# A change to a kernel

A Trainium2 kernel in raw Bass. Each change is traced through the code before it is run; then its result is given, and at the end why.

## The inputs

From the reference program:

~~~python
kernel_name = 'mk_dlrm_tower_d1_rec_r8_ce2d71'
~~~

The reference program's inputs, by name, type and shape:

~~~text
dense_ctx: float32 [512, 16]
ids: int32 [512, 27]
tbl_0: float32 [1000, 128]
tbl_1: float32 [125000, 128]
tbl_2: float32 [1250, 128]
tbl_3: float32 [1250, 128]
tbl_4: float32 [1250, 128]
tbl_5: float32 [12500, 128]
tbl_6: float32 [1000, 128]
tbl_7: float32 [1000, 128]
tbl_8: float32 [12500, 128]
tbl_9: float32 [12500, 128]
tbl_10: float32 [1000, 128]
tbl_11: float32 [12500, 128]
tbl_12: float32 [12500, 128]
tbl_13: float32 [1000, 128]
tbl_14: float32 [1000, 128]
tbl_15: float32 [12500, 128]
tbl_16: float32 [1250, 128]
tbl_17: float32 [1000, 128]
tbl_18: float32 [1250, 128]
tbl_19: float32 [12500, 128]
tbl_20: float32 [1250, 128]
tbl_21: float32 [12500, 128]
tbl_22: float32 [1250, 128]
tbl_23: float32 [1250, 128]
tbl_24: float32 [1250, 128]
tbl_25: float32 [1250, 128]
tbl_26: float32 [1250, 128]
W_top1: float32 [367, 512]
b_top1: float32 [512]
W_top2: float32 [512, 256]
b_top2: float32 [256]
W_top3: float32 [256, 1]
~~~

## The kernel

This version passes the check below.

~~~python
import concourse.bass as bass
from concourse import mybir
from contextlib import ExitStack
VOCAB = [1000, 125000, 1250, 1250, 1250, 12500, 1000, 1000, 12500, 12500, 1000, 12500, 12500, 1000, 1000,
         12500, 1250, 1000, 1250, 12500, 1250, 12500, 1250, 1250, 1250, 1250, 1250]
NF = len(VOCAB)
P = 128
BATCH = 512
BT = BATCH // P
FP = 32
S = 4
NG = P // S
JQ = 4
NC = (NF + JQ - 1) // JQ
JW = NC * JQ
IN = NF - 1
WIDE = (S - 1) * FP + IN
NI = [min(JQ * (c + 1) - 1, IN) for c in range(NC)]
ROW0 = [sum(NI[:c]) for c in range(NC + 1)]
ZR = ROW0[NC]
DENSE = 16
H1, H2 = 512, 256
M1, M2 = H1 // P, H2 // P
ONEHOT_ROWS = 1000
NO = 7
ONEHOT = [f for f in range(NF) if VOCAB[f] == ONEHOT_ROWS][:NO]
KT = 8
KP = ONEHOT_ROWS // KT
GATHER = [f for f in range(NF) if f not in ONEHOT]
NO0 = 7
ORDER = GATHER + ONEHOT[::-1]
NGA = [NF - NO0, NF - NO]
CH = 4
CHUNKS = [[list(range(a, min(a + CH, NGA[b // 2]))) for a in range(0, NGA[b // 2], CH)] for b in range(BT)]
CHUNK0 = [sum(len(CHUNKS[a]) for a in range(b)) for b in range(BT + 1)]
UNITS = [(0, t) for t in range(NO0)] + [(1, t) for t in range(NO)]
HALF = BATCH // 2
KG = 2
GROUPS = KT // KG
RING = 5
WARM = 13
AHEAD = 2
RAW = 3
SETS = 8
SQ = NG // SETS
EARLY = 1
FILL = {
    0: dict(first=(1, 1), second=(1, 1), layer1=(1, 1), layer2=(0, 1), layer3=(0, 1)),
    1: dict(first=(1, 1), second=(1, 1), layer1=(1, 1), layer2=(0, 1), layer3=(0, 1)),
    2: dict(first=(0, 1), second=(0, 1), layer1=(0, 1), layer2=(0, 1), layer3=(0, 1)),
    3: dict(first=(0, 0), second=(0, 0), layer1=(0, 0), layer2=(0, 0), layer3=(0, 0)),
}
def order():
    units = [("look_up", u, 0) for u in range(len(UNITS))]
    chunks = [[("rows", b, c) for c in range(len(CHUNKS[b]))] for b in range(BT)] + [[]]
    def take(queue, n):
        taken = queue[:n]
        del queue[:n]
        return taken
    out = take(units, 2)
    while len(units) > NO:
        out += take(units, 1) + take(chunks[0], 1)
    for _ in range(EARLY):
        out += take(units, 1) + take(chunks[0], 1)
    out += chunks[0]
    for b in range(BT):
        out += [("dots", b, h) for h in range(SETS)]
        for stage in ("first", "second", "layer1", "layer2", "layer3"):
            n_units, n_chunks = FILL[b][stage]
            out += take(units, n_units) + take(chunks[b + 1], n_chunks)
            out.append((stage, b, 0))
        if b == 1:
            out += units
        out += chunks[b + 1]
    return out
ORDER_OF_STAGES = order()
def compare_ahead(stages):
    units = [x for x in stages if x[0] == "look_up"]
    out = [units[0]]
    for x in stages:
        if x[0] != "look_up":
            out.append(x)
        elif x != units[-1]:
            out.append(units[units.index(x) + 1])
    return out
def tower(nc, tables, gather_ids, onehot_ids, constants, dense_t, w1, b1, w2, b2, w3, y):
    fp32, fp32r, fp16, i32 = mybir.dt.float32, mybir.dt.float32r, mybir.dt.float16, mybir.dt.int32
    ALU = mybir.AluOpType
    ACT = mybir.ActivationFunctionType
    with ExitStack() as ctx:
        def sb(name, shape, dt):
            return ctx.enter_context(nc.sbuf_tensor(name, shape, dt))
        def sem(name):
            return ctx.enter_context(nc.semaphore(name))
        ids_sb = sb("ids_sb", [P, BT, NF], i32)
        consts = sb("consts", [P, P + 1], fp32)
        ident, minus_row0 = consts[:, 0:P], consts[:, P:P + 1]
        warm = sb("warm", [P, BATCH], mybir.dt.bfloat16)
        w1_sb = sb("w1_sb", [P, JQ, H1], fp32)
        b1_sb = sb("b1_sb", [P, M1], fp32)
        w2_sb = sb("w2_sb", [P, M1, H2], fp32)
        b2_sb = sb("b2_sb", [P, M2], fp32)
        w3_sb = sb("w3_sb", [P, M2], fp32)
        rows = sb("rows", [P, 2, NGA[0], P], fp32)
        rowsT = sb("rowsT", [P, BATCH, FP], fp32)
        raw = sb("raw", [KP, RAW, KT * P], fp32)
        top = sb("top", [KP, NO, KT * P], fp32r)
        low = sb("low", [KP, NO, KT * P], fp32r)
        raw_ids = sb("raw_ids", [P, RAW, BATCH], i32)
        ids_wide = sb("ids_wide", [KP, NO, BATCH], fp16)
        hot = sb("hot", [KP, RING, KG, HALF], fp32r)
        dots = sb("dots", [WIDE, JW, NG], fp32)
        dotsQ = sb("dotsQ", [P, S, ZR], fp32)
        dotsT = sb("dotsT", [P, JQ, BATCH], fp32)
        h1 = sb("h1", [P, M1, P], fp32)
        h2 = sb("h2", [P, M2, P], fp32)
        y_sb = sb("y_sb", [1, BATCH], fp32)
        ps = ctx.enter_context(nc.psum_tensor("ps", [P, 8, 512], fp32))
        TR = [0, 1]
        DOT = [4, 5]
        Q0, Q1 = 6, 7
        FIRST = [(Q0, (0, 1, 2)), (Q1, (3, 4)), (DOT[0], (5,)), (DOT[1], (6,))]
        HID = [DOT[0], DOT[1], Q0, Q1]
        def acc(u):
            return ps[:, Q1 if u < NO0 and u % 2 else 2, 0:HALF]
        ids_in = sem("ids_in")
        consts_in = sem("consts_in")
        raw_ids_in = [sem(f"raw_ids_in{t}") for t in range(NO)]
        mlp_in = sem("mlp_in")
        raw_in = [sem(f"raw_in{t}") for t in range(NO)]
        rows_in = [[sem(f"rows_in{b}_{c}") for c in range(len(CHUNKS[b]))] for b in range(BT)]
        warm_ready = sem("warm_ready")
        pads_zero = sem("pads_zero")
        ids_stored = sem("ids_stored")
        top_ready = sem("top_ready")
        low_ready = sem("low_ready")
        hot_ready = sem("hot_ready")
        hot_used = sem("hot_used")
        acc_stored = sem("acc_stored")
        tr_ready = sem("tr_ready")
        tr_stored = sem("tr_stored")
        dots_ready = sem("dots_ready")
        dots_dve_stored = sem("dots_dve_stored")
        dots_act_stored = sem("dots_act_stored")
        q_ready = sem("q_ready")
        q_dve_stored = sem("q_dve_stored")
        q_act_stored = sem("q_act_stored")
        z_ready = sem("z_ready")
        z_dve_stored = sem("z_dve_stored")
        z_act_stored = sem("z_act_stored")
        h1_ready = sem("h1_ready")
        h1_dve_stored = sem("h1_dve_stored")
        h1_act_stored = sem("h1_act_stored")
        h2_ready = sem("h2_ready")
        h2_dve_stored = sem("h2_dve_stored")
        h2_act_stored = sem("h2_act_stored")
        y_ready = sem("y_ready")
        y_stored = sem("y_stored")
        y_out = sem("y_out")
        block = ctx.enter_context(nc.Block())
        @block.sync
        def _(sp):
            def load_ids(t):
                sp.dma_start(raw_ids[:, t % RAW, :], onehot_ids[t:t + 1, :].broadcast_to([P, BATCH])).then_inc(raw_ids_in[t], 16)
            def load_table(t):
                src = tables[ONEHOT[t]].rearrange("(p k) d -> p (k d)", k=KT)
                for a, b in ((0, 120), (120, KP)):
                    sp.dma_start(raw[a:b, t % RAW, :], src[a:b, :]).then_inc(raw_in[t], 16)
            sp.dma_start(ids_sb[:], gather_ids).then_inc(ids_in, 16)
            load_table(0)
            for t in range(1, NO):
                if t >= RAW:
                    sp.wait_ge(ids_stored, t - RAW + 1)
                load_ids(t)
                if t >= RAW:
                    sp.wait_ge(low_ready, t - RAW + 1)
                load_table(t)
            sp.wait_ge(acc_stored, NO0)
            for q in range(JQ):
                sp.dma_start(w1_sb[:, q, :], w1[:, q, :]).then_inc(mlp_in, 16)
            for dst, src in ((b1_sb[:], b1), (w2_sb[:], w2), (b2_sb[:], b2), (w3_sb[:], w3),
                             (dotsT[ZR:ZR + DENSE, 0, :], dense_t)):
                sp.dma_start(dst, src).then_inc(mlp_in, 16)
            sp.wait_ge(y_stored, BT)
            sp.dma_start(y, y_sb[:]).then_inc(y_out, 16)
            sp.wait_ge(y_out, 16)
        @block.gpsimd
        def _(pool):
            pool.wait_ge(ids_in, 16)
            for b in range(BT):
                for c, chunk in enumerate(CHUNKS[b]):
                    if b >= 2:
                        pool.wait_ge(tr_ready, CHUNK0[b - 2] + c + 1)
                    for n in chunk:
                        f = ORDER[n]
                        nc.gpsimd.indirect_dma_start(
                            out=rows[:, b % 2, n, :], out_offset=None, in_=tables[f],
                            in_offset=bass.IndirectOffsetOnAxis(ap=ids_sb[:, b, f:f + 1], axis=0),
                        ).then_inc(rows_in[b][c], 16)
        @block.tensor
        def _(pe):
            def keep_warm(n):
                for _ in range(n):
                    nc.tensor.matmul(ps[:, DOT[0], :], warm[:, 0:P], warm[:], start=True, stop=True)
            def look_up(u):
                half, t = UNITS[u]
                if half == 0 or t >= NO0:
                    pe.wait_ge(top_ready, t + 1)
                    pe.wait_ge(low_ready, t + 1)
                if u >= 2:
                    pe.wait_ge(acc_stored, u - 1 if u < NO0 else u)
                for k in range(KT):
                    i, n = divmod(u * KT + k, KG)
                    if n == 0:
                        pe.wait_ge(hot_ready, i + 1)
                    hot_k = hot[:, i % RING, n, :]
                    nc.tensor.matmul(acc(u), top[:, t, k * P:(k + 1) * P], hot_k, start=(k == 0), stop=False)
                    last = nc.tensor.matmul(acc(u), low[:, t, k * P:(k + 1) * P], hot_k, start=False,
                                            stop=(k == KT - 1))
                    if n == KG - 1:
                        last.then_inc(hot_used, 1)
            def transpose_rows(b, c):
                i = CHUNK0[b] + c
                if i == 0:
                    pe.wait_ge(consts_in, 16)
                pe.wait_ge(rows_in[b][c], 16 * len(CHUNKS[b][c]))
                if i >= 2:
                    pe.wait_ge(tr_stored, i - 1)
                for n, f in enumerate(CHUNKS[b][c]):
                    last = nc.tensor.transpose(ps[:, TR[i % 2], n * P:(n + 1) * P], rows[:, b % 2, f, :], ident)
                last.then_inc(tr_ready, 1)
            def multiply_rows(b, h):
                i = b * SETS + h
                if h == 0:
                    pe.wait_ge(pads_zero, b // 2 + 1)
                    pe.wait_ge(tr_stored, CHUNK0[b + 1])
                    pe.wait_ge(acc_stored, len(UNITS) if b >= 2 else NO0)
                if i >= 2:
                    pe.wait_ge(dots_dve_stored, i - 1)
                    pe.wait_ge(dots_act_stored, i - 1)
                for g in range(SQ):
                    at = b * P + (h * SQ + g) * S
                    four = rowsT[:, at:at + S, :]
                    out = ps[0:WIDE, DOT[i % 2], g * S * JW:(g + 1) * S * JW].rearrange("p (s j) -> p s j", s=S)
                    last = nc.tensor.matmul(out, four.rearrange("p s f -> p (s f)")[:, 0:WIDE], four[:, :, 0:JW],
                                            start=True, stop=True)
                last.then_inc(dots_ready, 1)
            def first_transposes(b):
                pe.wait_ge(dots_dve_stored, (b + 1) * SETS)
                pe.wait_ge(dots_act_stored, (b + 1) * SETS)
                if b:
                    pe.wait_ge(y_stored, b)
                for bank, sets in FIRST:
                    for n, c in enumerate(sets):
                        last = nc.tensor.transpose(ps[:, bank, n * P:n * P + WIDE],
                                                   dots[:, c * JQ:(c + 1) * JQ, :].rearrange("p q g -> p (q g)"),
                                                   ident[0:WIDE, 0:WIDE])
                    last.then_inc(q_ready, 1)
            def second_transposes(b):
                pe.wait_ge(q_dve_stored, b + 1)
                pe.wait_ge(q_act_stored, b + 1)
                for bank, pair in ((Q0, (0, 1)), (Q1, (2, 3))):
                    for n, s in enumerate(pair):
                        last = nc.tensor.transpose(ps[0:ZR, bank, n * P:(n + 1) * P], dotsQ[:, s, :], ident)
                    last.then_inc(z_ready, 1)
            def layer1(b):
                if b == 0:
                    pe.wait_ge(mlp_in, (JQ + 5) * 16)
                for m in range(M1):
                    for q in range(JQ):
                        if m == 0:
                            pe.wait_ge(z_dve_stored, JQ * b + q + 1)
                            pe.wait_ge(z_act_stored, JQ * b + q + 1)
                        k = ZR + DENSE if q == 0 else ZR
                        last = nc.tensor.matmul(ps[:, HID[m], 0:P], w1_sb[0:k, q, m * P:(m + 1) * P],
                                                dotsT[0:k, q, b * P:(b + 1) * P], start=(q == 0), stop=(q == JQ - 1))
                    last.then_inc(h1_ready, 1)
            def layer2(b):
                seen = 0
                for m, k in ((0, 0), (0, 1), (0, 2), (1, 0), (0, 3), (1, 1), (1, 2), (1, 3)):
                    if k == seen:
                        pe.wait_ge((h1_dve_stored, h1_act_stored)[k % 2], 2 * b + k // 2 + 1)
                        seen += 1
                    last = nc.tensor.matmul(ps[:, HID[m], 0:P], w2_sb[:, k, m * P:(m + 1) * P],
                                            h1[:, k, :], start=(k == 0), stop=(k == M1 - 1))
                    if k == M1 - 1:
                        last.then_inc(h2_ready, 1)
            def layer3(b):
                for k in range(M2):
                    pe.wait_ge((h2_dve_stored, h2_act_stored)[k], b + 1)
                    last = nc.tensor.matmul(ps[0:1, Q0, 0:P], w3_sb[:, k:k + 1], h2[:, k, :],
                                            start=(k == 0), stop=(k == M2 - 1))
                last.then_inc(y_ready, 1)
            pe.wait_ge(warm_ready, 1)
            keep_warm(WARM)
            for stage, b, n in ORDER_OF_STAGES:
                if stage == "look_up":
                    look_up(b)
                elif stage == "rows":
                    transpose_rows(b, n)
                elif stage == "dots":
                    multiply_rows(b, n)
                elif stage == "first":
                    first_transposes(b)
                elif stage == "second":
                    second_transposes(b)
                elif stage == "layer1":
                    layer1(b)
                elif stage == "layer2":
                    layer2(b)
                else:
                    layer3(b)
        def store_dots(copy, b, h, lanes):
            for s in lanes:
                part = slice(s * FP, min((s + 1) * FP, WIDE))
                src = ps[part, DOT[(b * SETS + h) % 2], 0:SQ * S * JW].rearrange(
                    "p (g s j) -> p j g s", g=SQ, s=S)[:, :, :, s]
                last = copy(dots[part, :, h * SQ:(h + 1) * SQ], src)
            return last
        def store_first(wait, copy, b, places):
            for place in places:
                bank, sets = FIRST[place]
                wait(q_ready, len(FIRST) * b + place + 1)
                for n, c in enumerate(sets):
                    src = ps[:, bank, n * P:(n + 1) * P].rearrange("p (s i) -> p s i", s=S)
                    last = copy(dotsQ[:, :, ROW0[c]:ROW0[c + 1]], src[:, :, 0:NI[c]])
            return last
        def store_second(copy, b, pair, q):
            src = ps[0:ZR, (Q0, Q1)[pair], 0:2 * P].rearrange("p (s q g) -> p q s g", s=2, q=JQ)
            dst = dotsT[0:ZR, :, b * P + pair * 2 * NG:b * P + (pair + 1) * 2 * NG]
            return copy(dst.rearrange("p q (s g) -> p q s g", s=2)[:, q], src[:, q])
        @block.scalar
        def _(act):
            def take_top(t):
                act.wait_ge(raw_in[t], 32)
                nc.scalar.copy(top[:, t, :], raw[:, t % RAW, :]).then_inc(top_ready, 1)
            def store_ids(t):
                act.wait_ge(raw_ids_in[t], 16)
                nc.scalar.activation(ids_wide[:, t, :], raw_ids[0:KP, t % RAW, :], ACT.Identity,
                                     bias=minus_row0[0:KP]).then_inc(ids_stored, 1)
            def look_up(u):
                half, t = UNITS[u]
                if u + AHEAD < NO:
                    store_ids(u + AHEAD)
                    take_top(u + AHEAD)
                act.wait_ge(hot_used, (u + 1) * GROUPS)
                nc.scalar.copy(rowsT[:, half * HALF:(half + 1) * HALF, NF - 1 - t], acc(u)).then_inc(acc_stored, 1)
            def store_rows(b, c):
                i = CHUNK0[b] + c
                act.wait_ge(tr_ready, i + 1)
                n, w = CHUNKS[b][c][0], len(CHUNKS[b][c])
                src = ps[:, TR[i % 2], 0:w * P].rearrange("p (f s) -> p s f", f=w)
                nc.scalar.copy(rowsT[:, b * P:(b + 1) * P, n:n + w], src).then_inc(tr_stored, 1)
            act.dma_start(raw_ids[:, 0, :], onehot_ids[0:1, :].broadcast_to([P, BATCH])).then_inc(raw_ids_in[0], 16)
            act.dma_start(consts[:], constants).then_inc(consts_in, 16)
            act.wait_ge(consts_in, 16)
            for t in range(AHEAD):
                store_ids(t)
                take_top(t)
            for stage, b, n in ORDER_OF_STAGES:
                if stage == "look_up":
                    look_up(b)
                elif stage == "rows":
                    store_rows(b, n)
                elif stage == "dots":
                    act.wait_ge(dots_ready, b * SETS + n + 1)
                    store_dots(nc.scalar.copy, b, n, (2, 3)).then_inc(dots_act_stored, 1)
                elif stage == "first":
                    store_first(act.wait_ge, nc.scalar.copy, b, (1, 3)).then_inc(q_act_stored, 1)
                elif stage == "second":
                    act.wait_ge(z_ready, 2 * b + 2)
                    for q in range(JQ):
                        store_second(nc.scalar.copy, b, 1, q).then_inc(z_act_stored, 1)
                elif stage == "layer1":
                    for m in (1, 3):
                        act.wait_ge(h1_ready, M1 * b + m + 1)
                        nc.scalar.activation(h1[:, m, :], ps[:, HID[m], 0:P],
                                             ACT.Relu, bias=b1_sb[:, m:m + 1]).then_inc(h1_act_stored, 1)
                elif stage == "layer2":
                    act.wait_ge(h2_ready, M2 * b + 2)
                    nc.scalar.activation(h2[:, 1, :], ps[:, HID[1], 0:P],
                                         ACT.Relu, bias=b2_sb[:, 1:2]).then_inc(h2_act_stored, 1)
        @block.vector
        def _(dve):
            def take_low(t):
                dve.wait_ge(top_ready, t + 1)
                nc.vector.tensor_tensor(low[:, t, :], raw[:, t % RAW, :], top[:, t, :],
                                        ALU.subtract).then_inc(low_ready, 1)
            def look_up(u):
                if 0 < u < NO:
                    take_low(u)
                if u < NO:
                    dve.wait_ge(ids_stored, u + 1)
                half, t = UNITS[u]
                ids = ids_wide[:, t, half * HALF:(half + 1) * HALF]
                for k in range(KT):
                    i, n = divmod(u * KT + k, KG)
                    if n == 0 and i >= RING:
                        dve.wait_ge(hot_used, i - RING + 1)
                    last = nc.vector.tensor_scalar(hot[:, i % RING, n, :], ids, float(k), None,
                                                   ALU.is_equal)
                    if n == KG - 1:
                        last.then_inc(hot_ready, 1)
                if u == 0:
                    take_low(0)
            def zero_pads(half):
                nc.vector.memset(rowsT[:, half * HALF:(half + 1) * HALF, NF:FP], 0.0).then_inc(pads_zero, 1)
            nc.vector.memset(warm[:], 0.0).then_inc(warm_ready, 1)
            zero_pads(0)
            for stage, b, n in compare_ahead(ORDER_OF_STAGES):
                if stage == "look_up":
                    look_up(b)
                elif stage == "dots":
                    dve.wait_ge(dots_ready, b * SETS + n + 1)
                    store_dots(nc.vector.tensor_copy, b, n, (0, 1)).then_inc(dots_dve_stored, 1)
                elif stage == "first":
                    store_first(dve.wait_ge, nc.vector.tensor_copy, b, (0, 2)).then_inc(q_dve_stored, 1)
                elif stage == "second":
                    dve.wait_ge(z_ready, 2 * b + 1)
                    for q in range(JQ):
                        store_second(nc.vector.tensor_copy, b, 0, q).then_inc(z_dve_stored, 1)
                elif stage == "layer1":
                    for m in (0, 2):
                        dve.wait_ge(h1_ready, M1 * b + m + 1)
                        nc.vector.tensor_scalar(h1[:, m, :], ps[:, HID[m], 0:P], b1_sb[:, m:m + 1], 0.0,
                                                ALU.add, ALU.max).then_inc(h1_dve_stored, 1)
                elif stage == "layer2":
                    dve.wait_ge(h2_ready, M2 * b + 1)
                    nc.vector.tensor_scalar(h2[:, 0, :], ps[:, HID[0], 0:P],
                                            b2_sb[:, 0:1], 0.0, ALU.add, ALU.max).then_inc(h2_dve_stored, 1)
                elif stage == "layer3":
                    if b == 0:
                        zero_pads(1)
                    dve.wait_ge(y_ready, b + 1)
                    nc.vector.tensor_copy(y_sb[:, b * P:(b + 1) * P], ps[0:1, Q0, 0:P]).then_inc(y_stored, 1)
def kernel(**inputs):
    import numpy as np
    import concourse.bacc as bacc
    from concourse.bass_utils import run_bass_kernel_spmd
    ids = np.asarray(inputs["ids"]).reshape(BT, S, NG, NF).transpose(2, 1, 0, 3).reshape(P, BT, NF)
    onehot_ids = ids[:, :, ONEHOT].transpose(2, 1, 0).reshape(NO, BATCH)
    w_top1 = np.asarray(inputs["W_top1"])
    w1 = np.zeros((P, JQ, H1), w_top1.dtype)
    for j in range(1, NF):
        for i in range(j):
            a, c = sorted((ORDER[i], ORDER[j]))
            w1[ROW0[j // JQ] + i, j % JQ] = w_top1[a * NF - a * (a + 1) // 2 + c - a - 1]
    w1[ZR:ZR + DENSE, 0] = w_top1[NF * (NF - 1) // 2:]
    args = {
        "gather_ids": ids,
        "onehot_ids": onehot_ids,
        "constants": np.concatenate([np.eye(P), -KT * np.arange(P)[:, None]], 1).astype(np.float32),
        "dense_t": np.asarray(inputs["dense_ctx"]).T,
        "w1": w1,
        "b1": np.asarray(inputs["b_top1"]).reshape(M1, P).T,
        "w2": np.asarray(inputs["W_top2"]).reshape(M1, P, H2).transpose(1, 0, 2),
        "b2": np.asarray(inputs["b_top2"]).reshape(M2, P).T,
        "w3": np.asarray(inputs["W_top3"]).reshape(M2, P).T,
    }
    nc = bacc.Bacc("TRN2", target_bir_lowering=False, num_devices=1)
    arrays = {}
    def dram(name, a):
        arrays[name] = np.ascontiguousarray(a)
        return nc.dram_tensor(name, arrays[name].shape, mybir.dt.from_np(arrays[name].dtype), kind="ExternalInput").ap()
    tables = [dram(f"tbl_{f}", inputs[f"tbl_{f}"]) for f in range(NF)]
    args = {name: dram(name, a) for name, a in args.items()}
    y = nc.dram_tensor("y", (1, BATCH), mybir.dt.float32, kind="ExternalOutput").ap()
    tower(nc, tables, y=y, **args)
    r = run_bass_kernel_spmd(nc, [arrays], core_ids=[0])
    return r.results[0]["y"].reshape(BATCH, 1)
~~~

## The check

Each version is built for the chip and then run in the instruction-level simulator with its race detector on. The run must end, and the outputs must be finite and agree with the reference within bounds. A version can fail by a data race, a semaphore race, a deadlock, NaN or inf, wrong values, a read of memory that it has not written, or a refusal by the build. The simulator fills memory that was never written with NaN and refuses most reads of bytes that still belong to an earlier tile. The race detector takes semaphore waits and drains, with what follows from them, as order. Queue order serves between TensorE's matmuls and transposes, except in the row-tile case below; on another engine it does not order a compute instruction's write after an earlier compute instruction's read, whatever the distance. It also counts as data races, when nothing orders them, two engines on one PSUM bank and 32-partition quadrant, reads included; two matmuls from different row tiles of one tiling mode into one bank and quadrant; and two Pool instructions in which different Q7 cores both read or both write the same 16 partitions, the cores being counted from each operand's start partition. A wait on an engine's compute instruction covers its earlier compute instructions. Most reads of SBUF or PSUM bytes last written under another tensor's name are refused, padding included.

## Change 1, to the kernel above

~~~diff
--- before.py
+++ after.py
@@ -10,45 +10,50 @@
 FP = 32
 S = 4
 NG = P // S
-JQ = 4
-NC = (NF + JQ - 1) // JQ
-JW = NC * JQ
+JQ = 3
+NC = NF // JQ
 IN = NF - 1
 WIDE = (S - 1) * FP + IN
 NI = [min(JQ * (c + 1) - 1, IN) for c in range(NC)]
 ROW0 = [sum(NI[:c]) for c in range(NC + 1)]
 ZR = ROW0[NC]
 DENSE = 16
+DENSE_PRODUCTS = ((0, 0), (0, 1), (1, 0), (1, 1), (0, 2), (2, 0))
 H1, H2 = 512, 256
 M1, M2 = H1 // P, H2 // P
-ONEHOT_ROWS = 1000
-NO = 7
-ONEHOT = [f for f in range(NF) if VOCAB[f] == ONEHOT_ROWS][:NO]
-KT = 8
-KP = ONEHOT_ROWS // KT
+KP = 125
+SMALL = [f for f in range(NF) if VOCAB[f] == 1000]
+LARGER = [f for f in range(NF) if VOCAB[f] == 1250][:1]
+ONEHOT = SMALL + LARGER
+KT = [VOCAB[f] // KP for f in ONEHOT]
+NO, NO0 = len(ONEHOT), len(SMALL)
+TILE0 = [sum(KT[:t]) if t < NO0 else 2 * KT[0] * (t - NO0) for t in range(NO)]
 GATHER = [f for f in range(NF) if f not in ONEHOT]
-NO0 = 7
 ORDER = GATHER + ONEHOT[::-1]
 NGA = [NF - NO0, NF - NO]
 CH = 4
 CHUNKS = [[list(range(a, min(a + CH, NGA[b // 2]))) for a in range(0, NGA[b // 2], CH)] for b in range(BT)]
+CHUNKS[-1][-1:] = [CHUNKS[-1][-1][:-1], CHUNKS[-1][-1][-1:]]
 CHUNK0 = [sum(len(CHUNKS[a]) for a in range(b)) for b in range(BT + 1)]
 UNITS = [(0, t) for t in range(NO0)] + [(1, t) for t in range(NO)]
 HALF = BATCH // 2
 KG = 2
-GROUPS = KT // KG
+GROUP0 = [sum(KT[t] // KG for _, t in UNITS[:u]) for u in range(len(UNITS) + 1)]
 RING = 5
 WARM = 13
 AHEAD = 2
+SPLIT_AT = [t - AHEAD if t < NO0 else NO0 + 2 * (t - NO0) + 4 for t in range(NO)]
+ROWS = 6
 RAW = 3
 SETS = 8
 SQ = NG // SETS
 EARLY = 1
+ALTERNATE = NO0 + EARLY
 FILL = {
-    0: dict(first=(1, 1), second=(1, 1), layer1=(1, 1), layer2=(0, 1), layer3=(0, 1)),
-    1: dict(first=(1, 1), second=(1, 1), layer1=(1, 1), layer2=(0, 1), layer3=(0, 1)),
-    2: dict(first=(0, 1), second=(0, 1), layer1=(0, 1), layer2=(0, 1), layer3=(0, 1)),
-    3: dict(first=(0, 0), second=(0, 0), layer1=(0, 0), layer2=(0, 0), layer3=(0, 0)),
+    0: dict(first=(1, 1, 0), second=(1, 1, 0), layer1=(1, 1, 0), layer2=(1, 2, 0), layer3=(0, 0, 1)),
+    1: dict(first=(1, 1, 0), second=(1, 1, 0), layer1=(1, 1, 0), layer2=(0, 2, 0), layer3=(0, 0, 1)),
+    2: dict(first=(0, 2, 0), second=(0, 1, 0), layer1=(0, 1, 0), layer2=(0, 2, 0), layer3=(0, 0, 1)),
+    3: dict(first=(0, 0, 0), second=(0, 0, 0), layer1=(0, 0, 0), layer2=(0, 0, 0), layer3=(0, 0, 0)),
 }
 def order():
     units = [("look_up", u, 0) for u in range(len(UNITS))]
@@ -63,17 +68,20 @@
     for _ in range(EARLY):
         out += take(units, 1) + take(chunks[0], 1)
     out += chunks[0]
+    sets = [[("dots", b, h) for h in range(SETS)] for b in range(BT)] + [[]]
     for b in range(BT):
-        out += [("dots", b, h) for h in range(SETS)]
+        out += sets[b]
         for stage in ("first", "second", "layer1", "layer2", "layer3"):
-            n_units, n_chunks = FILL[b][stage]
-            out += take(units, n_units) + take(chunks[b + 1], n_chunks)
+            n_units, n_chunks, n_sets = FILL[b][stage]
+            out += take(units, n_units) + take(chunks[b + 1], n_chunks) + take(sets[b + 1], n_sets)
             out.append((stage, b, 0))
         if b == 1:
             out += units
         out += chunks[b + 1]
     return out
 ORDER_OF_STAGES = order()
+def count_before(kind, stage):
+    return sum(x[0] == kind for x in ORDER_OF_STAGES[:ORDER_OF_STAGES.index(stage)])
 def compare_ahead(stages):
     units = [x for x in stages if x[0] == "look_up"]
     out = [units[0]]
@@ -83,8 +91,9 @@
         elif x != units[-1]:
             out.append(units[units.index(x) + 1])
     return out
-def tower(nc, tables, gather_ids, onehot_ids, constants, dense_t, w1, b1, w2, b2, w3, y):
+def tower(nc, tables, gather_ids, onehot_ids, constants, dense_t, w_dense, w1, b1, w2, b2, w3, y):
     fp32, fp32r, fp16, i32 = mybir.dt.float32, mybir.dt.float32r, mybir.dt.float16, mybir.dt.int32
+    bf16 = mybir.dt.bfloat16
     ALU = mybir.AluOpType
     ACT = mybir.ActivationFunctionType
     with ExitStack() as ctx:
@@ -93,40 +102,50 @@
         def sem(name):
             return ctx.enter_context(nc.semaphore(name))
         ids_sb = sb("ids_sb", [P, BT, NF], i32)
-        consts = sb("consts", [P, P + 1], fp32)
-        ident, minus_row0 = consts[:, 0:P], consts[:, P:P + 1]
-        warm = sb("warm", [P, BATCH], mybir.dt.bfloat16)
-        w1_sb = sb("w1_sb", [P, JQ, H1], fp32)
+        consts = sb("consts", [P, P + 2], fp32)
+        ident, minus_row0 = consts[:, 0:P], consts[:, P:P + 2]
+        scratch = sb("scratch", [P, 1], bf16)
+        warm = sb("warm", [P, BATCH], bf16)
+        w1_sb = sb("w1_sb", [ZR, JQ, H1], fp32)
+        parts = sb("parts", [2 * DENSE, 3, BATCH], bf16)
+        denseK = sb("denseK", [len(DENSE_PRODUCTS) * DENSE, BATCH], bf16)
+        w_denseK = sb("w_denseK", [len(DENSE_PRODUCTS) * DENSE, H1], bf16)
         b1_sb = sb("b1_sb", [P, M1], fp32)
         w2_sb = sb("w2_sb", [P, M1, H2], fp32)
         b2_sb = sb("b2_sb", [P, M2], fp32)
         w3_sb = sb("w3_sb", [P, M2], fp32)
-        rows = sb("rows", [P, 2, NGA[0], P], fp32)
+        rows = sb("rows", [P, ROWS, CH, P], fp32)
         rowsT = sb("rowsT", [P, BATCH, FP], fp32)
-        raw = sb("raw", [KP, RAW, KT * P], fp32)
-        top = sb("top", [KP, NO, KT * P], fp32r)
-        low = sb("low", [KP, NO, KT * P], fp32r)
+        raw = sb("raw", [KP, RAW, max(KT) * P], fp32)
+        top = sb("top", [KP, sum(KT[:NO0]), P], fp32r)
+        low = sb("low", [KP, sum(KT[:NO0]), P], fp32r)
         raw_ids = sb("raw_ids", [P, RAW, BATCH], i32)
         ids_wide = sb("ids_wide", [KP, NO, BATCH], fp16)
         hot = sb("hot", [KP, RING, KG, HALF], fp32r)
-        dots = sb("dots", [WIDE, JW, NG], fp32)
-        dotsQ = sb("dotsQ", [P, S, ZR], fp32)
-        dotsT = sb("dotsT", [P, JQ, BATCH], fp32)
+        dots = sb("dots", [WIDE, 2, NF, NG], fp32)
+        dotsQ = sb("dotsQ", [JQ * NG, S, ZR], fp32)
+        dotsT = sb("dotsT", [ZR, JQ, BATCH], fp32)
+        dense = dotsT[0:2 * DENSE, 0, :]
+        rest = dotsT[0:2 * DENSE, 1, :]
         h1 = sb("h1", [P, M1, P], fp32)
         h2 = sb("h2", [P, M2, P], fp32)
         y_sb = sb("y_sb", [1, BATCH], fp32)
         ps = ctx.enter_context(nc.psum_tensor("ps", [P, 8, 512], fp32))
         TR = [0, 1]
         DOT = [4, 5]
+        Z0, Z1 = 2, 3
         Q0, Q1 = 6, 7
-        FIRST = [(Q0, (0, 1, 2)), (Q1, (3, 4)), (DOT[0], (5,)), (DOT[1], (6,))]
-        HID = [DOT[0], DOT[1], Q0, Q1]
+        FIRST = [(Q0, (0, 1, 2)), (Q1, (3, 4)), (Z0, (5, 6)), (Z1, (7, 8))]
+        HID = [Z0, Z1, Q0, Q1]
         def acc(u):
-            return ps[:, Q1 if u < NO0 and u % 2 else 2, 0:HALF]
+            return ps[:, DOT[0] if u >= ALTERNATE else Q1 if u % 2 else Z1, 0:HALF]
         ids_in = sem("ids_in")
         consts_in = sem("consts_in")
         raw_ids_in = [sem(f"raw_ids_in{t}") for t in range(NO)]
         mlp_in = sem("mlp_in")
+        dense_in = sem("dense_in")
+        parts_ready = sem("parts_ready")
+        denseK_in = sem("denseK_in")
         raw_in = [sem(f"raw_in{t}") for t in range(NO)]
         rows_in = [[sem(f"rows_in{b}_{c}") for c in range(len(CHUNKS[b]))] for b in range(BT)]
         warm_ready = sem("warm_ready")
@@ -163,24 +182,35 @@
             def load_ids(t):
                 sp.dma_start(raw_ids[:, t % RAW, :], onehot_ids[t:t + 1, :].broadcast_to([P, BATCH])).then_inc(raw_ids_in[t], 16)
             def load_table(t):
-                src = tables[ONEHOT[t]].rearrange("(p k) d -> p (k d)", k=KT)
+                src = tables[ONEHOT[t]].rearrange("(p k) d -> p (k d)", k=KT[t])
                 for a, b in ((0, 120), (120, KP)):
-                    sp.dma_start(raw[a:b, t % RAW, :], src[a:b, :]).then_inc(raw_in[t], 16)
+                    sp.dma_start(raw[a:b, t % RAW, 0:KT[t] * P], src[a:b, :]).then_inc(raw_in[t], 16)
             sp.dma_start(ids_sb[:], gather_ids).then_inc(ids_in, 16)
             load_table(0)
-            for t in range(1, NO):
+            for t in range(1, NO0):
                 if t >= RAW:
                     sp.wait_ge(ids_stored, t - RAW + 1)
                 load_ids(t)
                 if t >= RAW:
                     sp.wait_ge(low_ready, t - RAW + 1)
                 load_table(t)
+            sp.dma_start(dotsT[0:DENSE, 0, :], dense_t).then_inc(dense_in, 16)
+            sp.dma_start(dotsT[DENSE:2 * DENSE, 0, :], w_dense).then_inc(dense_in, 16)
             sp.wait_ge(acc_stored, NO0)
             for q in range(JQ):
                 sp.dma_start(w1_sb[:, q, :], w1[:, q, :]).then_inc(mlp_in, 16)
-            for dst, src in ((b1_sb[:], b1), (w2_sb[:], w2), (b2_sb[:], b2), (w3_sb[:], w3),
-                             (dotsT[ZR:ZR + DENSE, 0, :], dense_t)):
+            for dst, src in ((b1_sb[:], b1), (w2_sb[:], w2), (b2_sb[:], b2), (w3_sb[:], w3)):
                 sp.dma_start(dst, src).then_inc(mlp_in, 16)
+            sp.wait_ge(parts_ready, 1)
+            for n, (a, b) in enumerate(DENSE_PRODUCTS):
+                rows_n = slice(n * DENSE, (n + 1) * DENSE)
+                sp.dma_start(denseK[rows_n, :], parts[0:DENSE, a, :]).then_inc(denseK_in, 16)
+                sp.dma_start(w_denseK[rows_n, :], parts[DENSE:2 * DENSE, b, :]).then_inc(denseK_in, 16)
+            for t in range(NO0, NO):
+                sp.wait_ge(ids_stored, t - RAW + 1)
+                load_ids(t)
+                sp.wait_ge(low_ready, t - RAW + 1)
+                load_table(t)
             sp.wait_ge(y_stored, BT)
             sp.dma_start(y, y_sb[:]).then_inc(y_out, 16)
             sp.wait_ge(y_out, 16)
@@ -189,12 +219,13 @@
             pool.wait_ge(ids_in, 16)
             for b in range(BT):
                 for c, chunk in enumerate(CHUNKS[b]):
-                    if b >= 2:
-                        pool.wait_ge(tr_ready, CHUNK0[b - 2] + c + 1)
-                    for n in chunk:
+                    i = CHUNK0[b] + c
+                    if i >= ROWS:
+                        pool.wait_ge(tr_ready, i - ROWS + 1)
+                    for k, n in enumerate(chunk):
                         f = ORDER[n]
                         nc.gpsimd.indirect_dma_start(
-                            out=rows[:, b % 2, n, :], out_offset=None, in_=tables[f],
+                            out=rows[:, i % ROWS, k, :], out_offset=None, in_=tables[f],
                             in_offset=bass.IndirectOffsetOnAxis(ap=ids_sb[:, b, f:f + 1], axis=0),
                         ).then_inc(rows_in[b][c], 16)
         @block.tensor
@@ -207,16 +238,24 @@
                 if half == 0 or t >= NO0:
                     pe.wait_ge(top_ready, t + 1)
                     pe.wait_ge(low_ready, t + 1)
-                if u >= 2:
-                    pe.wait_ge(acc_stored, u - 1 if u < NO0 else u)
-                for k in range(KT):
-                    i, n = divmod(u * KT + k, KG)
+                if u < ALTERNATE:
+                    if u >= 2:
+                        pe.wait_ge(acc_stored, u - 1)
+                else:
+                    if u > ALTERNATE:
+                        pe.wait_ge(acc_stored, u)
+                    sets = count_before("dots", ("look_up", u, 0))
+                    if sets:
+                        pe.wait_ge(dots_dve_stored, (sets - 1) // 2 * 2 + 1)
+                        pe.wait_ge(dots_act_stored, (sets - 1) // 2 * 2 + 1)
+                for k in range(KT[t]):
+                    i, n = GROUP0[u] + k // KG, k % KG
                     if n == 0:
                         pe.wait_ge(hot_ready, i + 1)
                     hot_k = hot[:, i % RING, n, :]
-                    nc.tensor.matmul(acc(u), top[:, t, k * P:(k + 1) * P], hot_k, start=(k == 0), stop=False)
-                    last = nc.tensor.matmul(acc(u), low[:, t, k * P:(k + 1) * P], hot_k, start=False,
-                                            stop=(k == KT - 1))
+                    nc.tensor.matmul(acc(u), top[:, TILE0[t] + k, :], hot_k, start=(k == 0), stop=False)
+                    last = nc.tensor.matmul(acc(u), low[:, TILE0[t] + k, :], hot_k, start=False,
+                                            stop=(k == KT[t] - 1))
                     if n == KG - 1:
                         last.then_inc(hot_used, 1)
             def transpose_rows(b, c):
@@ -226,23 +265,24 @@
                 pe.wait_ge(rows_in[b][c], 16 * len(CHUNKS[b][c]))
                 if i >= 2:
                     pe.wait_ge(tr_stored, i - 1)
-                for n, f in enumerate(CHUNKS[b][c]):
-                    last = nc.tensor.transpose(ps[:, TR[i % 2], n * P:(n + 1) * P], rows[:, b % 2, f, :], ident)
+                for n in range(len(CHUNKS[b][c])):
+                    last = nc.tensor.transpose(ps[:, TR[i % 2], n * P:(n + 1) * P], rows[:, i % ROWS, n, :], ident)
                 last.then_inc(tr_ready, 1)
             def multiply_rows(b, h):
                 i = b * SETS + h
                 if h == 0:
                     pe.wait_ge(pads_zero, b // 2 + 1)
                     pe.wait_ge(tr_stored, CHUNK0[b + 1])
-                    pe.wait_ge(acc_stored, len(UNITS) if b >= 2 else NO0)
+                if h == 0 or DOT[i % 2] == DOT[0]:
+                    pe.wait_ge(acc_stored, count_before("look_up", ("dots", b, h)))
                 if i >= 2:
                     pe.wait_ge(dots_dve_stored, i - 1)
                     pe.wait_ge(dots_act_stored, i - 1)
                 for g in range(SQ):
                     at = b * P + (h * SQ + g) * S
                     four = rowsT[:, at:at + S, :]
-                    out = ps[0:WIDE, DOT[i % 2], g * S * JW:(g + 1) * S * JW].rearrange("p (s j) -> p s j", s=S)
-                    last = nc.tensor.matmul(out, four.rearrange("p s f -> p (s f)")[:, 0:WIDE], four[:, :, 0:JW],
+                    out = ps[0:WIDE, DOT[i % 2], g * S * NF:(g + 1) * S * NF].rearrange("p (s j) -> p s j", s=S)
+                    last = nc.tensor.matmul(out, four.rearrange("p s f -> p (s f)")[:, 0:WIDE], four[:, :, 0:NF],
                                             start=True, stop=True)
                 last.then_inc(dots_ready, 1)
             def first_transposes(b):
@@ -252,8 +292,8 @@
                     pe.wait_ge(y_stored, b)
                 for bank, sets in FIRST:
                     for n, c in enumerate(sets):
-                        last = nc.tensor.transpose(ps[:, bank, n * P:n * P + WIDE],
-                                                   dots[:, c * JQ:(c + 1) * JQ, :].rearrange("p q g -> p (q g)"),
+                        last = nc.tensor.transpose(ps[0:JQ * NG, bank, n * P:n * P + WIDE],
+                                                   dots[:, b % 2, c * JQ:(c + 1) * JQ, :].rearrange("p q g -> p (q g)"),
                                                    ident[0:WIDE, 0:WIDE])
                     last.then_inc(q_ready, 1)
             def second_transposes(b):
@@ -261,19 +301,22 @@
                 pe.wait_ge(q_act_stored, b + 1)
                 for bank, pair in ((Q0, (0, 1)), (Q1, (2, 3))):
                     for n, s in enumerate(pair):
-                        last = nc.tensor.transpose(ps[0:ZR, bank, n * P:(n + 1) * P], dotsQ[:, s, :], ident)
+                        last = nc.tensor.transpose(ps[0:ZR, bank, n * JQ * NG:(n + 1) * JQ * NG], dotsQ[:, s, :], ident[0:JQ * NG, 0:JQ * NG])
                     last.then_inc(z_ready, 1)
             def layer1(b):
                 if b == 0:
-                    pe.wait_ge(mlp_in, (JQ + 5) * 16)
+                    pe.wait_ge(mlp_in, (JQ + 4) * 16)
                 for m in range(M1):
                     for q in range(JQ):
                         if m == 0:
                             pe.wait_ge(z_dve_stored, JQ * b + q + 1)
                             pe.wait_ge(z_act_stored, JQ * b + q + 1)
-                        k = ZR + DENSE if q == 0 else ZR
-                        last = nc.tensor.matmul(ps[:, HID[m], 0:P], w1_sb[0:k, q, m * P:(m + 1) * P],
-                                                dotsT[0:k, q, b * P:(b + 1) * P], start=(q == 0), stop=(q == JQ - 1))
+                        nc.tensor.matmul(ps[:, HID[m], 0:P], w1_sb[:, q, m * P:(m + 1) * P],
+                                         dotsT[:, q, b * P:(b + 1) * P], start=(q == 0), stop=False)
+                    if b == 0 and m == 0:
+                        pe.wait_ge(denseK_in, 2 * len(DENSE_PRODUCTS) * 16)
+                    last = nc.tensor.matmul(ps[:, HID[m], 0:P], w_denseK[:, m * P:(m + 1) * P],
+                                            denseK[:, b * P:(b + 1) * P], start=False, stop=True)
                     last.then_inc(h1_ready, 1)
             def layer2(b):
                 seen = 0
@@ -313,37 +356,41 @@
         def store_dots(copy, b, h, lanes):
             for s in lanes:
                 part = slice(s * FP, min((s + 1) * FP, WIDE))
-                src = ps[part, DOT[(b * SETS + h) % 2], 0:SQ * S * JW].rearrange(
+                src = ps[part, DOT[(b * SETS + h) % 2], 0:SQ * S * NF].rearrange(
                     "p (g s j) -> p j g s", g=SQ, s=S)[:, :, :, s]
-                last = copy(dots[part, :, h * SQ:(h + 1) * SQ], src)
+                last = copy(dots[part, b % 2, :, h * SQ:(h + 1) * SQ], src)
             return last
         def store_first(wait, copy, b, places):
             for place in places:
                 bank, sets = FIRST[place]
                 wait(q_ready, len(FIRST) * b + place + 1)
                 for n, c in enumerate(sets):
-                    src = ps[:, bank, n * P:(n + 1) * P].rearrange("p (s i) -> p s i", s=S)
+                    src = ps[0:JQ * NG, bank, n * P:(n + 1) * P].rearrange("p (s i) -> p s i", s=S)
                     last = copy(dotsQ[:, :, ROW0[c]:ROW0[c + 1]], src[:, :, 0:NI[c]])
             return last
         def store_second(copy, b, pair, q):
-            src = ps[0:ZR, (Q0, Q1)[pair], 0:2 * P].rearrange("p (s q g) -> p q s g", s=2, q=JQ)
+            src = ps[0:ZR, (Q0, Q1)[pair], 0:2 * JQ * NG].rearrange("p (s q g) -> p q s g", s=2, q=JQ)
             dst = dotsT[0:ZR, :, b * P + pair * 2 * NG:b * P + (pair + 1) * 2 * NG]
             return copy(dst.rearrange("p q (s g) -> p q s g", s=2)[:, q], src[:, q])
         @block.scalar
         def _(act):
             def take_top(t):
                 act.wait_ge(raw_in[t], 32)
-                nc.scalar.copy(top[:, t, :], raw[:, t % RAW, :]).then_inc(top_ready, 1)
+                if t >= NO0:
+                    act.wait_ge(hot_used, GROUP0[NO0 + 2 * (t - NO0) + 2])
+                nc.scalar.copy(top[:, TILE0[t]:TILE0[t] + KT[t], :].rearrange("p k d -> p (k d)"),
+                               raw[:, t % RAW, 0:KT[t] * P]).then_inc(top_ready, 1)
             def store_ids(t):
                 act.wait_ge(raw_ids_in[t], 16)
                 nc.scalar.activation(ids_wide[:, t, :], raw_ids[0:KP, t % RAW, :], ACT.Identity,
-                                     bias=minus_row0[0:KP]).then_inc(ids_stored, 1)
+                                     bias=minus_row0[0:KP, t // NO0:t // NO0 + 1]).then_inc(ids_stored, 1)
             def look_up(u):
                 half, t = UNITS[u]
-                if u + AHEAD < NO:
-                    store_ids(u + AHEAD)
-                    take_top(u + AHEAD)
-                act.wait_ge(hot_used, (u + 1) * GROUPS)
+                for t_next in range(AHEAD, NO):
+                    if SPLIT_AT[t_next] == u:
+                        store_ids(t_next)
+                        take_top(t_next)
+                act.wait_ge(hot_used, GROUP0[u + 1])
                 nc.scalar.copy(rowsT[:, half * HALF:(half + 1) * HALF, NF - 1 - t], acc(u)).then_inc(acc_stored, 1)
             def store_rows(b, c):
                 i = CHUNK0[b] + c
@@ -353,6 +400,8 @@
                 nc.scalar.copy(rowsT[:, b * P:(b + 1) * P, n:n + w], src).then_inc(tr_stored, 1)
             act.dma_start(raw_ids[:, 0, :], onehot_ids[0:1, :].broadcast_to([P, BATCH])).then_inc(raw_ids_in[0], 16)
             act.dma_start(consts[:], constants).then_inc(consts_in, 16)
+            act.wait_ge(warm_ready, 1)
+            nc.scalar.activation(scratch[:], warm[:, 0:1], ACT.Identity)
             act.wait_ge(consts_in, 16)
             for t in range(AHEAD):
                 store_ids(t)
@@ -384,17 +433,28 @@
         def _(dve):
             def take_low(t):
                 dve.wait_ge(top_ready, t + 1)
-                nc.vector.tensor_tensor(low[:, t, :], raw[:, t % RAW, :], top[:, t, :],
-                                        ALU.subtract).then_inc(low_ready, 1)
+                tiles = slice(TILE0[t], TILE0[t] + KT[t])
+                nc.vector.tensor_tensor(low[:, tiles, :].rearrange("p k d -> p (k d)"), raw[:, t % RAW, 0:KT[t] * P],
+                                        top[:, tiles, :].rearrange("p k d -> p (k d)"), ALU.subtract).then_inc(low_ready, 1)
+            def split_dense(step):
+                if step == 0:
+                    dve.wait_ge(dense_in, 32)
+                    nc.vector.tensor_copy(parts[:, 0, :], dense)
+                elif step == 1:
+                    nc.vector.tensor_tensor(rest, dense, parts[:, 0, :], ALU.subtract)
+                elif step == 2:
+                    nc.vector.tensor_copy(parts[:, 1, :], rest)
+                elif step == 3:
+                    nc.vector.tensor_tensor(parts[:, 2, :], rest, parts[:, 1, :], ALU.subtract).then_inc(parts_ready, 1)
             def look_up(u):
-                if 0 < u < NO:
-                    take_low(u)
-                if u < NO:
-                    dve.wait_ge(ids_stored, u + 1)
                 half, t = UNITS[u]
+                if u and (half == 0 or t >= NO0):
+                    take_low(t)
+                if half == 0 or t >= NO0:
+                    dve.wait_ge(ids_stored, t + 1)
                 ids = ids_wide[:, t, half * HALF:(half + 1) * HALF]
-                for k in range(KT):
-                    i, n = divmod(u * KT + k, KG)
+                for k in range(KT[t]):
+                    i, n = GROUP0[u] + k // KG, k % KG
                     if n == 0 and i >= RING:
                         dve.wait_ge(hot_used, i - RING + 1)
                     last = nc.vector.tensor_scalar(hot[:, i % RING, n, :], ids, float(k), None,
@@ -413,6 +473,8 @@
                 elif stage == "dots":
                     dve.wait_ge(dots_ready, b * SETS + n + 1)
                     store_dots(nc.vector.tensor_copy, b, n, (0, 1)).then_inc(dots_dve_stored, 1)
+                    if b == 0:
+                        split_dense(n)
                 elif stage == "first":
                     store_first(dve.wait_ge, nc.vector.tensor_copy, b, (0, 2)).then_inc(q_dve_stored, 1)
                 elif stage == "second":
@@ -440,17 +502,17 @@
     ids = np.asarray(inputs["ids"]).reshape(BT, S, NG, NF).transpose(2, 1, 0, 3).reshape(P, BT, NF)
     onehot_ids = ids[:, :, ONEHOT].transpose(2, 1, 0).reshape(NO, BATCH)
     w_top1 = np.asarray(inputs["W_top1"])
-    w1 = np.zeros((P, JQ, H1), w_top1.dtype)
+    w1 = np.zeros((ZR, JQ, H1), w_top1.dtype)
     for j in range(1, NF):
         for i in range(j):
             a, c = sorted((ORDER[i], ORDER[j]))
             w1[ROW0[j // JQ] + i, j % JQ] = w_top1[a * NF - a * (a + 1) // 2 + c - a - 1]
-    w1[ZR:ZR + DENSE, 0] = w_top1[NF * (NF - 1) // 2:]
     args = {
         "gather_ids": ids,
         "onehot_ids": onehot_ids,
-        "constants": np.concatenate([np.eye(P), -KT * np.arange(P)[:, None]], 1).astype(np.float32),
+        "constants": np.concatenate([np.eye(P), -np.outer(np.arange(P), (KT[0], KT[-1]))], 1).astype(np.float32),
         "dense_t": np.asarray(inputs["dense_ctx"]).T,
+        "w_dense": w_top1[NF * (NF - 1) // 2:],
         "w1": w1,
         "b1": np.asarray(inputs["b_top1"]).reshape(M1, P).T,
         "w2": np.asarray(inputs["W_top2"]).reshape(M1, P, H2).transpose(1, 0, 2),
~~~

### Trace

1. Hunks in order.
- Constants: JQ=3, NC=9. One-hot list gains a 1250-row table, so KT=[8]*7+[10], NO=8, NO0=7. TILE0, GROUP0, SPLIT_AT, ROWS=6 and ALTERNATE=8 appear; batch 3's last chunk is split.
- `order()`: one `dots` set of b+1 moves ahead of `layer3` of b. `count_before` is new.
- Buffers: `scratch`, `parts`, `denseK`, `w_denseK`; `rows` becomes a ring, `dots` doubles, `top`/`low` hold 56 tiles; `dense`/`rest` alias `dotsT`.
- PSUM: FIRST and HID use banks 2, 3, 6, 7; `acc` uses 3/7, then 4.
- SP: dense loads, twelve `denseK`/`w_denseK` copies, table 7 loaded late. Pool: ring waits.
- PE: new waits, K=96 bf16 matmul in `layer1`. ACT: late split, scratch activation. DVE: `split_dense`. Host: w1, constants, w_dense.

2. Shapes. NI = 2,5,8,11,14,17,20,23,26, so ZR=126. `dots` set: SQ·S·NF = 4·4·27 = 432 fp32, inside a bank. First transposes: [122, 96] in, [96,122] out at n·128; the last element read is s=3, i=25, which is 121, inside the 122 written. Second: [96,126] in, [126,96] out at n·96; `0:2*JQ*NG` = 192 splits as 2·3·32. w1 rows: ROW0[j//3]+i with i<j≤3c+2 stay inside NI[c]. Surplus rows carry zero weight on finite data. All consistent.

3. Stage order. 15 units. Units 0..6 go with the five b=0 chunks, unit 7 by EARLY, then the dots of b=0. Units 8,9,10,11 precede first, second, layer1, layer2 of b=0; 12,13,14 precede first, second, layer1 of b=1. Chunks of b+1 before layer3: 1+1+1+2=5 for b=1 and b=2; 2+1+1+2=6 for b=3, whose chunks number 4 plus the two split ones. Hence the early `dots(b+1,0)`, which waits `tr_stored, CHUNK0[b+1+1]`, follows every chunk it needs. No cycle there. `dots(2,0)` needs `pads_zero` 2, raised by DVE at layer3 of b=0, earlier.

4. Bank 4 is shared by `acc` and even dots. Unit 8: sets=8, wait value (7//2)·2+1=7, covering set 6, the last even one. Units 9..11 wait `acc_stored` u. `dots(1,0)`, i=8, waits `acc_stored` 12; unit 12 sees 16 sets and waits 15, covering set 14; `dots(2,0)` waits 15. Units 0..7 alternate banks 3 and 7 with `acc_stored, u - 1`; `dots(0,0)` waits 8, so first_transposes finds 3 and 7 free. Every switch is covered.

5. Other banks. Layer1 writes bank 2 (DVE read place 2) and 3 (ACT read place 3): `q_dve_stored`/`q_act_stored` in second_transposes cover both. Banks 6 and 7 are covered by the z waits at m=0. Layer2 rewrites 2 after h1_dve and 3 after h1_act; layer3 rewrites 6 after h1_dve 2b+2. The next first_transposes waits `y_stored`, and layer3 has already waited on h2_act. The four sites close.

6. Table 7. `SPLIT_AT[7]` = 11, so ACT at unit 11 waits raw_ids_in, raw_in, and `hot_used, GROUP0[9]` = 36, meaning units 7 and 8 have finished with tiles 0..15; the new table takes 0..9. DVE writes `low` after `top_ready` 8, inheriting that. DVE's old reads of `top` precede through low_ready and PE. SP waits ids_stored 5 and low_ready 5: slot 7%3=1 last held table 4. SP reaches this after `parts_ready`, raised at dots(0,3), long before unit 11. Does compare_ahead deadlock? DVE unit 14 sits at unit 13's position; `take_low(7)` needs an ACT step already passed, and its group 60 waits hot_used 56, PE's unit 13. It proceeds.

7. One-hot arithmetic: bias column 1 is -10p, id-10p lies within ±1270, exact in fp16; five groups give GROUP0[15]=61. Column 26-7=19 is ORDER[19], the larger table; b=0,1 gather it (NGA[0]=20) and so write it for half 0.

8. `rows` ring: chunk i waits tr_ready i-5, so chunk i-6 has been transposed; PE had waited for that chunk's rows_in. Width 1 to 4 fits CH.

9. `split_dense` steps follow the stores of dots(0,0..3). Step 1 reads `parts[:, 0, :]`, written by step 0 with no semaphore: wait dots_ready 2 does not descend from step 0. Is this read after write exposed? Two `store_dots` copies stand between, and likewise before steps 2 and 3. The Trainium skill's Vector page says a stale read without a semaphore disappears with one intervening DVE op. The check's stated refusal regardless of distance concerns a write after a read, and no step overwrites what an earlier step read. Probably accepted; some risk stays, since the check names waits and drains as order.

10. Aliases. `rest` is `dotsT` plane 1, later overwritten by store_second of DVE and ACT. Both wait z_ready, whose PE waited q_dve_stored, raised after step 3. Dense DMAs were awaited through `dense_in, 32`. SP waits parts_ready, covering steps 0..3. Twelve copies give 192 = 2·6·16. mlp_in is 3+4=7 times 16.

11. Dense product: six bf16 pairs keep terms to roughly 2^-24. K=96 and K=126 start at partition 0; FP32 accumulation in one group, `start=(q == 0)` first, `stop=True` on the dense matmul. Both operands are bf16 in SBUF. The DVE subtractions have both inputs at partition 0.

12. Space in bytes per partition: ids 432, consts 520, scratch 2, warm 1024, w1 6144, parts 3072, denseK+w_denseK 2048, b1/b2/w3 32, w2 4096, rows 12288, rowsT 65536, raw 15360, top+low 57344, raw_ids 6144, ids_wide 8192, hot 10240, dots 6912, dotsQ 2016, dotsT 6144, h1+h2 3072, y 2048. Sum 212666, against about 208 KiB: little left. Rounding each tensor to 32 bytes adds 134, giving 212800. It fits, narrowly; the builder's actual rounding and any constants are not printed.

13. Scratch activation: `warm` is awaited by warm_ready, nothing reads `scratch`. The default bias is not shown in the code.

14. Weighing: no certain fault appears. The riskiest new access is the read of `parts[:, 0, :]` in step 1, closed by the intervening `store_dots(nc.vector.tensor_copy, b, n, (0, 1))`; next is the narrow space margin. The forecast is a pass, with a same-engine race or a space refusal as the remaining doubts.

Verdict before the run: it passes the check (chance of passing: 74 in 100).

### Result

The version failed with a data race.

~~~text
RaceCondition: Single-core race (core 0)
READ(parts) without proper synchronization with prior op WRITE(parts) which is DVE instruction #84, but this READ is only synchronized with DVE instructions through #73.
Prior Instruction I-1687 : DVE TensorCopy wait:S[dense_in]>=32 out=[dt.bfloat16@parts_set:[[1536, 32], [1, 512]]] in=[dt.float32@dotsT_set:[[1536, 32], [1, 512]]] 
Current Instruction I-1691 : DVE TensorTensor out=[dt.float32@dotsT_set+512:[[1536, 32], [1, 512]]] in=[dt.float32@dotsT_set:[[1536, 32], [1, 512]], dt.bfloat16@parts_set:[[1536, 32], [1, 512]]] op=AluOpType.subtract 
~~~

## Trying a fix

I-1687, DVE #84, is step 0 of `split_dense`, writing `parts[:, 0, :]`; I-1691 is step 1, which reads it but is ordered after DVE only through #73. Trace step 9 saw this read and wrongly let two intervening copies stand for order. The wait before step 1 is `dots_ready` 2, and the matmuls of set 1 await no DVE store of dots. `dots_ready` 3 and 4 bring back only `dots_dve_stored` 1 and 2, raised before steps 0 and 1. So step 2 reading `rest` and step 3 reading `rest` and `parts[:, 1, :]` are open too. The added function `split_dense` set this off, since only its last step increments. Each step must signal completion and the next await it; `parts_ready` can count all four, with SP awaiting 4.

~~~diff
--- before.py
+++ after.py
@@ -202,5 +202,5 @@
             for dst, src in ((b1_sb[:], b1), (w2_sb[:], w2), (b2_sb[:], b2), (w3_sb[:], w3)):
                 sp.dma_start(dst, src).then_inc(mlp_in, 16)
-            sp.wait_ge(parts_ready, 1)
+            sp.wait_ge(parts_ready, 4)
             for n, (a, b) in enumerate(DENSE_PRODUCTS):
                 rows_n = slice(n * DENSE, (n + 1) * DENSE)
@@ -440,10 +440,13 @@
                 if step == 0:
                     dve.wait_ge(dense_in, 32)
-                    nc.vector.tensor_copy(parts[:, 0, :], dense)
+                    nc.vector.tensor_copy(parts[:, 0, :], dense).then_inc(parts_ready, 1)
                 elif step == 1:
-                    nc.vector.tensor_tensor(rest, dense, parts[:, 0, :], ALU.subtract)
+                    dve.wait_ge(parts_ready, 1)
+                    nc.vector.tensor_tensor(rest, dense, parts[:, 0, :], ALU.subtract).then_inc(parts_ready, 1)
                 elif step == 2:
-                    nc.vector.tensor_copy(parts[:, 1, :], rest)
+                    dve.wait_ge(parts_ready, 2)
+                    nc.vector.tensor_copy(parts[:, 1, :], rest).then_inc(parts_ready, 1)
                 elif step == 3:
+                    dve.wait_ge(parts_ready, 3)
                     nc.vector.tensor_tensor(parts[:, 2, :], rest, parts[:, 1, :], ALU.subtract).then_inc(parts_ready, 1)
             def look_up(u):
~~~

Each step now waits for the increment of the one before it, and a wait on an engine's compute instruction covers its earlier compute instructions, so step 3 also sees `rest` from step 1. Every awaited increment stands earlier in the same queue, so no cycle arises. SP's count of 4 matches four increments, and no buffer or semaphore is added. What remains is a later fault that the first stop hid; the bank, ring and table 7 waits recount correctly. Chance of passing: 88 in 100.

The patched version passed the check.

The run confirms the order added between the four steps; the patched version was not run on a chip. It is a cure and gives up no part of the change. Each wait serves a read, and the code shows no other place to mend. The forecast's "Every awaited increment stands earlier in the same queue" is false for SP's wait for 4, whose increments are in DVE's queue; that closes no cycle. No run tested one wait alone.

## Why change 1 failed

The deciding rule is the check's: waits and drains make order, and between compute instructions queue order serves only for TensorE's matmuls and transposes, except in the row-tile case. Before the change DVE computed none of the dense input: a DMA loaded it, and PE's wait on `mlp_in` covered it.

On a chip the two `store_dots` copies stand between. The Trainium skill's Vector page reports that one intervening DVE op removed the stale reads it measured, which does not prove this pair safe.

The trace in hindsight. Step 9 reached the exact pair and correctly said that the wait for `dots_ready` 2 "does not descend from step 0". It then set the doubt mostly aside, noting that "some risk stays", on the strength of the chip's measured behaviour, and called it "Probably accepted". That answers a different question from the one the check asks.

It also took the sentence about a write after an earlier read as leaving a read after a write free. The check counts waits and drains as order and, between compute instructions, exempts only TensorE's matmuls and transposes, except in the row-tile case. The missing `.then_inc` in step 0, with `if i >= 2` in `multiply_rows`, showed the gap before the run.

Step 14 repeated the error by naming `store_dots` as the closing line. The space total in step 12 recounts to 212666 bytes, and the PSUM and group counts recounted from steps 4 and 6 hold. The patched version passed, so neither space nor those counts stopped it.

To carry over. When a change chains instructions of one engine other than TensorE through a buffer, find for each read a semaphore wait or a drain that orders it after the write. Intervening instructions may protect the chip, but this check does not count them as order.
